# A change to a kernel

A Trainium2 kernel in raw Bass. Each change is traced through the code before it is run; then its result is given, and at the end why.

## The inputs

From the reference program:

~~~python
kernel_name = 'mk_seq_postln_d2_jaxref_r4_3b41f1'
~~~

The reference program's inputs, by name, type and shape:

~~~text
L0_attn_hidden_states: float32 [1, 4096, 256]
L0_attn_Wq: float32 [256, 256]
L0_attn_bq: float32 [256]
L0_attn_Wk: float32 [256, 256]
L0_attn_bk: float32 [256]
L0_attn_Wv: float32 [256, 256]
L0_attn_bv: float32 [256]
L0_ffn_Wg: float32 [256, 8]
L0_ffn_Wu: float32 [8, 256, 512]
L0_ffn_Wd: float32 [8, 512, 256]
L0_ffn_W1: float32 [256, 512]
L0_ffn_W2: float32 [512, 256]
L1_attn_Wk: float32 [256, 256]
L1_attn_Wv: float32 [256, 256]
L1_attn_Wr: float32 [256, 256]
L1_attn_Wo: float32 [256, 256]
L1_attn_time_decay: float32 [256]
L1_attn_time_first: float32 [256]
L1_attn_mixer_scale: float32 [256]
L1_attn_Wfc: float32 [1024, 256]
L1_attn_Wmlp: float32 [256, 1024]
L1_attn_mlp_scale: float32 [256]
L1_ffn_Wg: float32 [256, 8]
L1_ffn_bg: float32 [8]
L1_ffn_W1: float32 [8, 256, 1024]
L1_ffn_W2: float32 [8, 256, 1024]
L1_ffn_W3: float32 [8, 1024, 256]
~~~

## The kernel

This version passes the check below. Parts that the changes do not touch are left out, as marked.

~~~python
from contextlib import ExitStack
import concourse.bass as bass
from concourse import mybir
F32 = mybir.dt.float32
F32R = mybir.dt.float32r
I32 = mybir.dt.int32
U32 = mybir.dt.uint32
ALU = mybir.AluOpType
ACT = mybir.ActivationFunctionType
AX = mybir.AxisListType
P = 128
T = 4096
D = 256
KD = D // P
TT = T // P
GRP = 512
NGRP = T // GRP
GT = GRP // P
H, HD = 16, 16
BLK = 64
NBLK = T // BLK
PAIRS = H // 2
VW = HD + 1
E = 8
# ... lines 25 to 28 left out
class Mem:
    def __init__(self, nc, ctx, tag):
        self.nc, self.ctx, self.tag = nc, ctx, tag
    def sb(self, name, shape, dt=F32):
        return self.ctx.enter_context(self.nc.sbuf_tensor(f"{self.tag}_{name}", shape, dt))
    def ps(self, name, shape, dt=F32):
        return self.ctx.enter_context(self.nc.psum_tensor(f"{self.tag}_{name}", shape, dt))
    def sem(self, name):
        sem = self.nc.alloc_semaphore(f"{self.tag}_{name}")
        taken.append(sem)
        return sem
# ... lines 40 to 45 left out
def project_qkv(nc, hsT, WqT, bq, WkT, bk, WvT, bv, qk_d, v_d):
    with ExitStack() as ctx:
# ... lines 48 to 56 left out
        part = [m.sb(f"part{i}", [P, 2, GRP], F32R) for i in range(2)]
# ... lines 58 to 60 left out
        weights_in, ones_set, scaled = m.sem("weights_in"), m.sem("ones_set"), m.sem("scaled")
# ... lines 62 to 71 left out
        def _(sp):
# ... lines 73 to 80 left out
            with sp.Fori(0, NGRP // 2) as i:
                for s in range(2):
                    sp.wait_ge(x_low, 2 * i)
                    sp.dma_start(x[s][:, :, :], src[:, :, bass.ds(i * 2 * GRP + s * GRP, GRP)]).then_inc(x_in[s], 16)
# ... lines 85 to 109 left out
        def _(dve):
            nc.vector.memset(v[:, :, :, :, HD:VW], 1.0).then_inc(ones_set, 1)
# ... lines 112 to 121 left out
            def finish(i):
                for j in range(4):
# ... lines 124 to 126 left out
                    nc.vector.tensor_copy(part[s][:, 0, :], whole[:, s, :]).then_inc(high_done, 1)
# ... lines 128 to 131 left out
                    nc.vector.tensor_tensor(
                        v[:, :, bass.ds(4 * i + j, 1), :, 0:HD].rearrange("p h t a d -> p (h t) a d"),
                        v_ps[s][:, :].rearrange("p (a h d) -> p h a d", a=2, d=HD),
                        bv_row[:, :].rearrange("p (a h d) -> p h a d", a=2, d=HD), ALU.add).then_inc(v_copied, 1)
# ... lines 136 to 142 left out
        def _(pe):
            pe.wait_ge(w_low, 1)
            def project(i, s):
                pe.wait_ge(x_low, i + 1)
                products = [(k, *term) for k in range(KD) for term in TERMS]
                for j in range(4):
# ... lines 149 to 155 left out
                    for n, (k, xp, wp) in enumerate(products):
                        mm = nc.tensor.matmul(v_ps[j % 2][:, :], x_part[s][xp][:, k, j * P:(j + 1) * P], w_part[wp][:, 2, k, :],
                                              start=(n == 0), stop=(n == len(products) - 1))
                    mm.then_inc(v_done, 1)
            skewed(pe, 0, 0, project)
        @block.gpsimd
        def _(pool):
            dst = qk_d.rearrange("t h (g p) n -> p t h g n", p=P)
            pool.wait_ge(ones_set, 1)
            with pool.Fori(0, NGRP) as i:
                for j in range(4):
                    t, g = j // 2, j % 2
                    pool.wait_ge(low_done, 4 * i + j + 1)
                    pool.dma_start(dst[:, t, :, g, bass.ds(i * GRP, GRP)], part[j % 2][:, :, :].bitcast(F32)
                                   ).then_inc(part_out[j % 2], 16)
                pool.wait_ge(v_copied, GT * (i + 1))
                pool.dma_start(v_d.rearrange("h p t v -> p h t v")[:, :, bass.ds(i * GT, GT), :],
                               v[:, :, bass.ds(i * GT, GT), :, :].rearrange("p h t a v -> p h t (a v)")
                               ).then_inc(v_out, 16)
            pool.wait_ge(v_out, 16 * NGRP)
            for s in range(2):
                pool.wait_ge(part_out[s], 16 * 2 * NGRP)
def attend(nc, qk_d, v_d, ident, ctx_d, sums_d):
# ... lines 179 to 192 stand in the diff
        k = [m.sb(f"k{i}", [P, T + LOCAL], F32R) for i in range(2)]
# ... lines 194 to 249 stand in the diff
            own = k[b][0:MROW, (l - 1) * BLK:(l - 1) * BLK + LOCAL]
            rows, cols = own.ap
# ... lines 252 to 365 stand in the diff
                    return nc.tensor.matmul(o_ps[QG * j:QG * j + VW, x0:x1], tile[:, a * VW:(a + 1) * VW], source,
                                            start=start, stop=stop, skip_group_check=True)
# ... lines 368 to 521 stand in the diff
                    pool.dma_start(to[:, first:first + 4 * BLK * (DB - 1)].rearrange("f (n t) -> f n t", t=4 * BLK)[:, :, 0:P],
                                   raw[c][QG * (2 * two + a):QG * (2 * two + a + 1), 0:DB - 1, :][rows]
                                   ).then_inc(raw_out[c], 16)
                pool.dma_start(to[:, T - 3 * BLK:T - BLK], raw[c][QG * a:QG * (a + 1), DB - 1, :][rows]).then_inc(raw_out[c], 16)
# ... lines 526 to 551 stand in the diff
    return not isinstance(g, int) or g > n
def skewed(eng, first, last, step, start=2):
    for g in range(first, start):
        step(g, g % 2)
    with eng.Fori(start // 2, NGRP // 2 - 1) as i:
        step(2 * i, 0)
        step(2 * i + 1, 1)
    for g in range(NGRP - 2, NGRP + last):
        step(g, g % 2)
def exists(g):
    return not isinstance(g, int) or 0 <= g < NGRP
class Norm:
    def __init__(self, nc, m, x, ready, out_d, ident=None, xT=None, out_rows=scratch_rows):
        self.out_rows = out_rows
        self.nc, self.x, self.ready, self.out_d, self.ident, self.xT = nc, x, ready, out_d, ident, xT
        self.y = [m.sb(f"y{i}", [P, GT, D]) for i in range(2)]
        self.part = [m.sb(f"part{i}", [P, GT, 6]) for i in range(2)]
        self.mean_var = [m.sb(f"mean_var{i}", [P, GT, 2]) for i in range(2)]
        self.std = [m.sb(f"std{i}", [P, GT]) for i in range(2)]
        self.inv = [m.sb(f"inv{i}", [P, GT]) for i in range(2)]
        self.eps = m.sb("eps", [P, 1])
        self.bank = [m.ps(f"turn{k}", [P, GRP]) for k in range(KD)] if xT is not None else None
        self.eps_set, self.parted, self.aggregated, self.std_done, self.inv_done, self.normed = (
            m.sem(a) for a in ("eps_set", "parted", "aggregated", "std_done", "inv_done", "normed"))
        self.turned, self.copied, self.passed = m.sem("turned"), m.sem("copied"), m.sem("ln_passed")
# ... lines 577 to 579 left out
    def stats(self, dve, g, s):
        dve.wait_ge(self.ready, GT * (g + 1))
        for j in range(GT):
            self.nc.vector.bn_stats(self.part[s][:, j, :], self.x[s][:, j, :]).then_inc(self.parted, 1)
        dve.wait_ge(self.parted, GT * (g + 1))
        dve.sem_inc(self.passed, 1)
        for j in range(GT):
            self.nc.vector.bn_aggr(self.mean_var[s][:, j, :], self.part[s][:, j, :]).then_inc(self.aggregated, 1)
# ... lines 588 to 594 left out
    def apply(self, dve, g, s):
        dve.wait_ge(self.std_done, g + 1)
        self.nc.vector.reciprocal(self.inv[s][:, :], self.std[s][:, :]).then_inc(self.inv_done, 1)
        if beyond(g, 1):
            dve.wait_ge(self.stored[s], 16 * (g // 2))
            if self.xT is not None:
                dve.wait_ge(self.turned, KD * (g - 1))
# ... lines 602 to 605 left out
    def turn(self, pe, g, s):
        pe.wait_ge(self.normed, GT * (g + 1))
        for k in range(KD):
            if beyond(g, 0):
                pe.wait_ge(self.copied, KD * (g - 1) + k + 1)
            for j in range(GT):
                mm = self.nc.tensor.transpose(self.bank[k][:, j * P:(j + 1) * P], self.y[s][:, j, k * P:(k + 1) * P],
                                              self.ident[:, :])
            mm.then_inc(self.turned, 1)
    def copy(self, act, g, s):
        for k in range(KD):
            act.wait_ge(self.turned, KD * g + k + 1)
            self.nc.scalar.copy(self.xT[:, k, bass.ds(g * GRP, GRP)], self.bank[k][:, :]).then_inc(self.copied, 1)
    def store(self, sp, g, s):
        sp.wait_ge(self.normed, GT * (g + 1))
        sp.dma_start(self.out_rows(self.out_d, g), self.y[s][:, :, :]).then_inc(self.stored[s], 16)
# ... lines 622 to 624 left out
def merge_heads(nc, hs, ctx_d, sums_d, ident, out_d, xT):
    with ExitStack() as ctx:
# ... lines 627 to 655 left out
        def _(pe):
            def bring(g, s):
                pe.wait_ge(in_[s], 48 * (g // 2 + 1))
                for j in range(GT):
                    if beyond(g, 0):
                        pe.wait_ge(multiplied, GT * (g - 1) + j + 1)
                    cols = slice(j * P, (j + 1) * P)
                    for k in range(KD):
                        nc.tensor.transpose(ps[j][:, k * P:(k + 1) * P], c[s][:, k, cols], ident[:, :])
                    nc.tensor.transpose(ps[j][:, D:D + H], z[s][:, cols], ident[0:H, 0:H]).then_inc(brought, 1)
# ... lines 666 to 696 left out
        def _(pool):
            def step(g, s):
                if beyond(g, 1):
                    pool.wait_ge(norm.normed, GT * (g - 1))
                for j in range(GT):
                    pool.wait_ge(multiplied, GT * g + j + 1)
                    nc.gpsimd.tensor_tensor(x[s][:, j, :], scaled[j][:, :], hidden[s][:, j, :], ALU.add).then_inc(added, 1)
# ... lines 704 to 712 left out
def combine(nc, x_d, y_d, weight, out_d):
    with ExitStack() as ctx:
# ... lines 715 to 717 left out
        first, summed = m.sem("first"), m.sem("summed")
# ... lines 719 to 742 left out
        def _(act):
            def step(g, s):
                if exists(g):
                    norm.root(act, g, s)
                if exists(g + 2):
                    if beyond(g, -1):
                        act.wait_ge(summed, GT * (g + 1))
                    for a in range(2):
                        act.dma_start(y[s][:, a, :, :], scratch_rows(y_d[a * T:(a + 1) * T, :], g + 2)).then_inc(y_in[s], 16)
            skewed(act, -2, 0, step)
def gather_pairs(nc, pool, g, s, pos, y_d, y, row_no, y_in, numbered, summed, passed):
    pool.wait_ge(y_in[s], 16 * 2 * GT * (g // 2))
    nc.gpsimd.tensor_copy(row_no[s][:, :, :], pos[:, :, bass.ds(g * GT, GT)]).then_inc(numbered, 1)
# ... lines 756 to 774 left out
def route(nc, tag, xT, Wg, bg, ident, upto, capacity, weight, pos, table, tile_expert, prefetch, shared=None):
# ... lines 776 to 781 left out
    with ExitStack() as ctx:
# ... lines 783 to 786 left out
        S = [P, E, TT]
        value, low, hit, cand = (m.sb(a, S) for a in ("value", "low", "hit", "cand"))
        expo = cand
        one = [m.sb(f"one{a}", S) for a in range(2)]
# ... lines 791 to 795 left out
        tiles, end, base = m.sb("tiles", [P, E]), m.sb("end", [P, E]), m.sb("base", [P, E])
# ... lines 797 to 808 left out
        nothing = m.sb("nothing", [P, P], F32R)
# ... lines 810 to 830 left out
        wg_in, row_done, row_copied, turned, logits_in = (m.sem("wg_in"), m.sem("row_done"), m.sem("row_copied"),
                                                          m.sem("turned"), m.sem("logits_in"))
        step, exp_in, exp_done, labels_in, counted = m.sem("step"), m.sem("exp_in"), m.sem("exp_done"), m.sem("labels_in"), m.sem("counted")
        iotas, made, placed = m.sem("iotas"), m.sem("made"), m.sem("placed")
        NW = 16 * (1 + (bg is not None))
        passed = m.sem("passed")
# ... lines 837 to 863 left out
        def _(pe):
# ... lines 865 to 881 left out
            def counts_of_labels():
                pe.wait_ge(labels_in, 1)
                flat = labels[:, :, :].rearrange("p e t -> p (e t)")
                nc.tensor.matmul(count_ps[:, 1, :], ones[:, :], flat, start=True, stop=True)
                nc.tensor.matmul(count_ps[:, 0, :], upto[:, :], flat, start=True, stop=True).then_inc(counted, 1)
                nc.tensor.matmul(table_ps[:, :, :].rearrange("p a n -> p (a n)"), nothing[:, :], nothing[:, 0:SIDES * NT],
                                 start=True, stop=False,
                                 skip_group_check=True)
            def burst(q):
                for r in range(RING):
                    pe.wait_ge(made, RING * q + r + 1)
                    nc.tensor.matmul(table_ps[:, r % SIDES, :], in_slot[r][:, :], in_tile[r][:, :], start=False, stop=False,
                                     skip_group_check=True).then_inc(placed, 1)
# ... lines 895 to 937 left out
            nc.tensor.matmul(table_ps[:, :, :].rearrange("p a n -> p (a n)"), nothing[:, :], nothing[:, 0:SIDES * NT],
                             start=False, stop=True,
                             skip_group_check=True).then_inc(placed, 1)
        @block.scalar
        def _(act):
# ... lines 943 to 972 left out
            def take(g, s):
                for j in range(GT):
                    act.wait_ge(y_done, GT * g + j + 1)
                    if beyond(g, 0):
                        act.wait_ge(summed, GT * (g - 1) + j + 1)
                    nc.scalar.copy(product[:, j, :], y_ps[j % 2][:, :]).then_inc(y_copied, 1)
# ... lines 979 to 994 left out
        def _(pool):
# ... lines 996 to 998 left out
            def add(g, s):
                pool.wait_ge(x_in[s], 16 * (g // 2 + 1))
                for j in range(GT):
                    pool.wait_ge(y_copied, GT * g + j + 1)
                    nc.gpsimd.tensor_tensor(y[s][:, j, :], product[:, j, :], y[s][:, j, :], ALU.add).then_inc(summed, 1)
# ... lines 1004 to 1138 left out
def experts_gelu(nc, x_d, wu, wd, w_in, ident, table, tile_expert, y_d):
# ... lines 1140 to 1143 left out
    with ExitStack() as ctx:
# ... lines 1145 to 1160 left out
        passed = m.sem("passed")
# ... lines 1162 to 1187 left out
        def _(pe):
# ... lines 1189 to 1219 left out
            def one(n, s):
                turn_h(n, s % 2)
                if not (isinstance(n, int) and n + 1 >= NT):
                    up(n + 1, (s + 1) % 2)
                if not (isinstance(n, int) and n + 2 >= NT):
                    turn_x(n + 2, (s + 2) % XS)
                down(n, s % 2)
# ... lines 1227 to 1285 left out
def experts_silu(nc, x_d, W1, W2, W3, w12, w3, w_in, ident, table, capacity, y_d):
# ... lines 1287 to 1289 left out
    CT = capacity // P
    HALF = capacity // 2
    AHEAD, RING = 2, 4
    with ExitStack() as ctx:
# ... lines 1294 to 1312 left out
        UNITS = 2 * KF
        passed = m.sem("passed")
# ... lines 1315 to 1369 left out
        def _(pe):
            def turn(e, s, j):
                if j == 0:
                    pe.wait_ge(x_in[s], 16 * CT * (e // 2 + 1))
                if beyond(e, 0) or j > 1:
                    pe.wait_ge(x_low, CT * e + j - 1)
                for k in range(KD):
                    mm = nc.tensor.transpose(x_ps[(s + j) % 2][:, k, :], x[s][:, j, k * P:(k + 1) * P], ident[:, :])
                mm.then_inc(x_turned, 1)
            def up(e, s, f):
# ... lines 1380 to 1382 left out
                for u in (2 * f, 2 * f + 1):
                    rows = slice(u % 2 * HALF, (u % 2 + 1) * HALF)
# ... lines 1385 to 1518 left out
        part = [m.sb(f"part{i}", [P, GT, 6]) for i in range(2)]
# ... lines 1520 to 1531 left out
        last = [m.sb(f"last{c}", [P, 1]) for c in range(KD)]
# ... lines 1533 to 1535 left out
        o_ps = [m.ps(f"o_ps{i}", [P, D]) for i in range(2)]
# ... lines 1537 to 1541 left out
        first, summed, numbered, passed, eps_set, parted, aggregated, std_done, inv_done, q1_done, q_done = (m.sem(a) for a in (
            "first", "summed", "numbered", "passed", "eps_set", "parted", "aggregated", "std_done", "inv_done", "q1_done", "q_done"))
# ... lines 1544 to 1760 left out
            def add(g, s):
                dve.wait_ge(normed, GT * (g + 1))
                if beyond(g, 1):
                    for used in (squared, paired, n2_done):
                        dve.wait_ge(used, GT * (g - 1))
                for j in range(GT):
                    dve.wait_ge(o_done, GT * g + j + 1)
                    nc.vector.tensor_tensor(x2[s][:, j, :], o_ps[j % 2][:, :], tile(x, g, j), ALU.add).then_inc(added, 1)
# ... lines 1769 to 1940 left out
            def add(g, s):
                if beyond(g, 1):
                    dve.wait_ge(norm.normed, GT * (g - 1))
                for j in range(GT):
                    dve.wait_ge(y_done, GT * g + j + 1)
                    nc.vector.tensor_tensor(out[s][:, j, :], y_ps[j % 2][:, :],
                                            x[:, bass.ds(g * GT + j, 1), :].rearrange("p a d -> p (a d)"),
                                            ALU.add).then_inc(summed, 1)
# ... lines 1949 to 1976 left out
    rows = [scratch(f"rows{i}", T, D) for i in range(2)]
    part = scratch("part", T, D)
# ... lines 1979 to 1981 left out
        ident, upto = m.sb("ident", [P, P]), m.sb("upto", [P, P])
# ... lines 1983 to 2058 left out
~~~

## The check

Each version is built for the chip and then run in the instruction-level simulator with its race detector on. The run must end, and the outputs must be finite and agree with the reference within bounds. A version can fail by a data race, a semaphore race, a deadlock, NaN or inf, wrong values, a read of memory that it has not written, or a refusal by the build. The simulator fills memory that was never written with NaN and refuses most reads of bytes that still belong to an earlier tile.

## Change 1, to the kernel above

~~~diff
--- before.py
+++ after.py
@@ -179,14 +179,14 @@
     FULL = 8
     DB = NBLK // 4
     STEPS = FULL + DB
-    UNITS = NBLK - 2 + 16
-    LEAD = 2
+    LEAD = 4
     ROWS, MROW = 97, 96
     CHUNKS = 4
     CB = NBLK // CHUNKS
     CT = T // CHUNKS
     LOCAL = 3 * BLK
     QG = 32
+    OUTS = DB + 1
     with ExitStack() as ctx:
         m = Mem(nc, ctx, "att")
         q = [m.sb(f"q{i}", [P, NBLK, 2 * BLK], F32R) for i in range(2)]
@@ -194,56 +194,65 @@
         kg = [m.sb(f"kg{i}", [P, 2 * BLK], F32R) for i in range(2)]
         v = [m.sb(f"v{i}", [P, TT, 2 * VW]) for i in range(2)]
         vg = [m.sb(f"vg{i}", [P, 3, 2 * VW]) for i in range(2)]
-        neg_max = m.sb("neg_max", [P, NBLK])
-        chunk_max = m.sb("chunk_max", [P, 2, 8])
+        neg_max = [m.sb(f"neg_max{i}", [P, NBLK]) for i in range(2)]
+        chunk_max = [m.sb(f"chunk_max{i}", [P, 2, 8]) for i in range(2)]
         max_row = m.sb("max_row", [NBLK, P], F32R)
         prob_f = [m.sb(f"prob_f{i}", [P, 8, P]) for i in range(2)]
         prob_g = [m.sb(f"prob_g{i}", [P, 4, P]) for i in range(2)]
         prob_b = [m.sb(f"prob_b{i}", [P, 2, 4, P]) for i in range(2)]
         raw = [m.sb(f"raw{i}", [P, DB, 2 * BLK]) for i in range(2)]
         raw_f = [m.sb(f"raw_f{i}", [2 * QG, 2 * BLK]) for i in range(2)]
+        halves = m.sb("halves", [P, 2 * BLK])
+        fold = m.sb("fold", [P, 2 * QG])
         m_ps = [m.ps(f"m_ps{i}", [P, 512]) for i in range(2)]
         g_ps = m.ps("g_ps", [P, 4, P])
         b_ps = [m.ps(f"b_ps{i}", [P, 2, 4, P]) for i in range(2)]
         o_ps = m.ps("o_ps", [P, 512])
         qk_in = [m.sem(f"qk_in{c}") for c in range(CHUNKS)]
         probs_cleared, o_cleared = m.sem("probs_cleared"), m.sem("o_cleared")
-        kg_in, v_in, cleared, ones_set = m.sem("kg_in"), m.sem("v_in"), m.sem("cleared"), m.sem("ones_set")
-        globals_ready = m.sem("globals_ready")
+        kg_in, v_in, ones_set = m.sem("kg_in"), m.sem("v_in"), m.sem("ones_set")
+        cleared = [m.sem(f"cleared{i}") for i in range(2)]
+        vg_cleared, globals_copied = m.sem("vg_cleared"), m.sem("globals_copied")
         m_done, m_reduced, max_ready = m.sem("m_done"), m.sem("m_reduced"), m.sem("max_ready")
         row_turned, row_ready, row_in = m.sem("row_turned"), m.sem("row_ready"), m.sem("row_in")
         g_done, g_exp = m.sem("g_done"), m.sem("g_exp")
         s_done, exp_done, pv_done, o_out = m.sem("s_done"), m.sem("exp_done"), m.sem("pv_done"), m.sem("o_out")
         raw_out = [m.sem(f"raw_out{i}") for i in range(2)]
-        passed, padded = m.sem("passed"), m.sem("padded")
+        padded = m.sem("padded")
         NOUT = 16
+        COPIES = 5
         block = ctx.enter_context(nc.Block())
-        def rounds(eng, one):
-            one(0, None, 0)
-            with eng.Fori(0, PAIRS // 2 - 1) as j:
-                one(2 * j + 1, 2 * j, 1)
-                one(2 * j + 2, 2 * j + 1, 0)
-            one(PAIRS - 1, PAIRS - 2, 1)
-            one(None, PAIRS - 1, 0)
         def blocks_of(n):
             return 4 if n < DB - 1 else 2
-        def m_units(s):
-            return [4 * s + i for i in range(blocks_of(s))] if s < DB else [2 * s + 30, 2 * s + 31]
-        def m_stream(p, b):
-            steps = [] if p is None else [(p, b, s) for s in range(LEAD, STEPS)]
-            if p is not None and b_next(p):
-                steps += [(p + 1, 1 - b, s) for s in range(LEAD)]
+        def plan():
+            bands, stretches = iter(range(1, NBLK - 1)), iter(range(16))
+            steps = []
+            for n in range(STEPS):
+                kinds = "bbbb" if LEAD <= n < LEAD + FULL else "bcb"
+                taken_now = [(kind, next(bands if kind == "b" else stretches, None)) for kind in kinds]
+                steps.append([u for u in taken_now if u[1] is not None])
             return steps
-        def b_next(p):
-            return not (isinstance(p, int) and p == PAIRS - 1)
+        M = plan()
+        UNITS = sum(len(units) for units in M)
+        FIRST = [sum(len(units) for units in M[:n]) for n in range(STEPS)]
+        def maxima_of(p, i):
+            if p is None:
+                return None
+            if i < STEPS - LEAD:
+                return p, i + LEAD
+            return (p + 1, i - (STEPS - LEAD)) if p + 1 < PAIRS else None
+        def steps():
+            for r in range(PAIRS + 1):
+                for i in range(STEPS):
+                    yield r if r < PAIRS else None, r - 1 if r > 0 else None, i
         qk = qk_d.rearrange("t h (a f) n -> t h a f n", a=2)
         def head(p, t, h, a):
             return qk[t, h, a, bass.ds(p * HD, HD), :]
-        def load_queries(eng, p, b, c):
+        def load_queries(eng, p, c):
             for a in range(2):
                 for i, h in enumerate((0, 0, 1)):
                     r = 48 * a + 16 * i
-                    eng.dma_start(q[b][r:r + HD, c * CB:(c + 1) * CB, a * BLK:(a + 1) * BLK].bitcast(F32),
+                    eng.dma_start(q[p % 2][r:r + HD, c * CB:(c + 1) * CB, a * BLK:(a + 1) * BLK].bitcast(F32),
                                   head(p, 0, h, a)[:, c * CT:(c + 1) * CT].rearrange("f (l t) -> f l t", t=BLK)
                                   ).then_inc(qk_in[c], 16)
         def local_and_global(b, l):
@@ -252,114 +261,112 @@
             return bass.AP(own.tensor, own.offset, [list(rows), [T - (l - 1) * BLK, 2], list(cols)])
         @block.sync
         def _(sp):
-            def load_globals(p, b):
+            def load_globals(p):
                 for a in range(2):
                     for i, h in enumerate((0, 1, 0)):
                         r = 48 * a + 16 * i
-                        sp.dma_start(k[b][r:r + HD, T:T + 2 * BLK].rearrange("f (g t) -> f g t", g=2).bitcast(F32),
+                        sp.dma_start(k[p % 2][r:r + HD, T:T + 2 * BLK].rearrange("f (g t) -> f g t", g=2).bitcast(F32),
                                      head(p, 1, h, a).rearrange("f (l t) -> f l t", t=BLK)[:, 0:NBLK:NBLK - 1, :]
                                      ).then_inc(kg_in, 16)
-            def load_keys(p, b, c):
+            def load_keys(p, c):
                 for a in range(2):
                     for i, h in enumerate((0, 1, 0)):
                         r = 48 * a + 16 * i
-                        sp.dma_start(k[b][r:r + HD, c * CT:(c + 1) * CT].bitcast(F32),
+                        sp.dma_start(k[p % 2][r:r + HD, c * CT:(c + 1) * CT].bitcast(F32),
                                      head(p, 1, h, a)[:, c * CT:(c + 1) * CT]).then_inc(qk_in[c], 16)
-            def load_values(p, b):
-                vp = v_d[bass.ds(p, 1)].rearrange("h p t v -> (h p) t v")
-                sp.dma_start(v[b][:, :, :], vp).then_inc(v_in, 16)
+            def load_values(p):
+                sp.dma_start(v[p % 2][:, :, :], v_d[p]).then_inc(v_in, 16)
             for p in range(2):
-                sp.wait_ge(ones_set, p + 1)
                 if p > 0:
                     sp.wait_ge(kg_in, 96 * p)
-                load_globals(p, p)
+                load_globals(p)
                 for c in range(CHUNKS):
                     if p > 0:
                         sp.wait_ge(qk_in[c], 192 * p)
-                    load_keys(p, p, c)
+                    load_keys(p, c)
                     if p > 0:
-                        sp.wait_ge(cleared, CHUNKS * p + c + 1)
-                        load_queries(sp, p, p, c)
+                        sp.wait_ge(cleared[1], c + 1)
+                        load_queries(sp, p, c)
                 if p > 0:
                     sp.wait_ge(v_in, 16 * p)
-                load_values(p, p)
-            def refill(p, b):
-                sp.wait_ge(kg_in, 96 * (p + 1))
-                sp.sem_inc(passed, 1)
-                load_globals(p + 1, 1 - b)
+                load_values(p)
+            for p in range(2, PAIRS):
+                sp.wait_ge(m_reduced, UNITS * (p - 1))
+                sp.wait_ge(globals_copied, COPIES * (p - 1))
+                sp.wait_ge(kg_in, 96 * p)
+                load_globals(p)
                 for c in range(CHUNKS):
-                    sp.wait_ge(s_done, (p - 1) * STEPS + FULL + min(CB // 4 * (c + 1), DB))
-                    sp.sem_inc(passed, 1)
-                    sp.wait_ge(qk_in[c], 192 * (p + 1))
-                    sp.sem_inc(passed, 1)
-                    load_keys(p + 1, 1 - b, c)
-                    load_queries(sp, p + 1, 1 - b, c)
-                sp.wait_ge(pv_done, p * STEPS)
-                sp.sem_inc(passed, 1)
-                sp.wait_ge(v_in, 16 * (p + 1))
-                sp.sem_inc(passed, 1)
-                load_values(p + 1, 1 - b)
-            with sp.Fori(0, PAIRS // 2 - 1) as j:
-                for r in range(2):
-                    sp.wait_ge(globals_ready, 2 * j + 1 + r)
-                    sp.sem_inc(passed, 1)
-                    refill(2 * j + 1 + r, (1 + r) % 2)
+                    sp.wait_ge(s_done, (p - 2) * STEPS + FULL + min(CB // 4 * (c + 1), DB))
+                    sp.wait_ge(qk_in[c], 192 * p)
+                    load_keys(p, c)
+                    load_queries(sp, p, c)
+                sp.wait_ge(pv_done, (p - 1) * STEPS)
+                sp.wait_ge(v_in, 16 * p)
+                load_values(p)
         @block.tensor
         def _(pe):
-            def maxima(p, b, s):
-                if s == 0:
+            seen = set()
+            def maxima(p, n, part):
+                if n == 0 and part == 0:
                     pe.wait_ge(kg_in, 96 * (p + 1))
-                    pe.wait_ge(row_ready, p)
-                for c in range(CHUNKS):
-                    if s < DB and (4 * s + 5) // CB == c and (s == 0 or (4 * s + 1) // CB < c):
+                kind, x = M[n][part]
+                chunks = (x // CB, (x + 1) // CB) if kind == "b" else ((0, NBLK - 1)[x // 8] // CB, x % 8 // 2)
+                for c in chunks:
+                    if (p, c) not in seen:
+                        seen.add((p, c))
                         pe.wait_ge(qk_in[c], 192 * (p + 1))
-                for u in m_units(s):
-                    pe.wait_ge(m_reduced, p * UNITS + max(u - 1, 0))
-                    bank = m_ps[u % 2]
-                    if u < NBLK - 2:
-                        l = 1 + u
-                        nc.tensor.matmul(bank[:, 0:2 * LOCAL].rearrange("p (a n) -> p a n", a=2), q[b][0:MROW, l, :],
-                                         local_and_global(b, l), start=True, stop=True).then_inc(m_done, 1)
-                    else:
-                        f = u - (NBLK - 2)
-                        l, chunk = (0 if f < 8 else NBLK - 1), f % 8
-                        nc.tensor.matmul(bank[:, :], q[b][0:MROW, l, :], k[b][0:MROW, chunk * 512:(chunk + 1) * 512],
-                                         start=True, stop=True).then_inc(m_done, 1)
-            def turn(p):
-                pe.wait_ge(max_ready, p + 1)
-                pe.sem_inc(passed, 1)
-                nc.tensor.transpose(m_ps[0][0:NBLK, 0:P], neg_max[:, :], ident[:, :]).then_inc(row_turned, 1)
-            def keys(c, l):
-                return k[c][0:ROWS, l * BLK:(l + 2) * BLK]
-            def scores(e, c, s):
-                if s == 0:
+                u = p * UNITS + FIRST[n] + part
+                if u >= 2:
+                    pe.wait_ge(m_reduced, u - 1)
+                bank, b = m_ps[u % 2], p % 2
+                if kind == "b":
+                    nc.tensor.matmul(bank[:, 0:2 * LOCAL].rearrange("p (a n) -> p a n", a=2), q[b][0:MROW, x, :],
+                                     local_and_global(b, x), start=True, stop=True).then_inc(m_done, 1)
+                else:
+                    l, stretch = (0, NBLK - 1)[x // 8], x % 8
+                    nc.tensor.matmul(bank[:, :], q[b][0:MROW, l, :], k[b][0:MROW, stretch * 512:(stretch + 1) * 512],
+                                     start=True, stop=True).then_inc(m_done, 1)
+            def keys(b, l):
+                return k[b][0:ROWS, l * BLK:(l + 2) * BLK]
+            def scores(e, s, part):
+                b, g = e % 2, e * STEPS + s
+                if s == 0 and part == 0:
                     pe.wait_ge(row_in, 16 * (e + 1))
-                if s == FULL:
-                    pe.wait_ge(globals_ready, e + 1)
+                if s == FULL and part == 0:
+                    pe.wait_ge(globals_copied, COPIES * (e + 1))
                 if s < FULL:
-                    pe.wait_ge(exp_done, e * STEPS + max(s - 1, 0))
+                    if part == 0 and g >= 2:
+                        pe.wait_ge(exp_done, g - 1)
                     flat = b_ps[s % 2][:, :, :, :].rearrange("p a l t -> p (a l t)")
-                    for i in range(4):
-                        mm = nc.tensor.matmul(flat[:, 2 * i * P:2 * (i + 1) * P], keys(c, 8 * s + 2 * i),
-                                              q[c][0:ROWS, 0:NBLK:NBLK - 1, :], start=True, stop=True)
-                    mm.then_inc(s_done, 1)
+                    for i in ((0,), (1, 2), (3,))[part]:
+                        mm = nc.tensor.matmul(flat[:, 2 * i * P:2 * (i + 1) * P], keys(b, 8 * s + 2 * i),
+                                              q[b][0:ROWS, 0:NBLK:NBLK - 1, :], start=True, stop=True)
+                    if part == 2:
+                        mm.then_inc(s_done, 1)
                     return
                 n = s - FULL
                 l0, nb = 1 + 4 * n, blocks_of(n)
-                pe.wait_ge(g_exp, e * DB + n)
-                nc.tensor.matmul(g_ps[:, 0:nb, :], kg[c][0:ROWS, :], q[c][0:ROWS, l0:l0 + nb, :],
-                                 start=True, stop=True).then_inc(g_done, 1)
-                pe.wait_ge(exp_done, e * STEPS + s - 1)
                 both = b_ps[s % 2][:, :, :, :]
-                mm = nc.tensor.matmul(both[:, 0, 0:nb, :], keys(c, l0 + 1), q[c][0:ROWS, l0:l0 + nb, :],
-                                      start=True, stop=True)
-                mm = nc.tensor.matmul(both[:, 1, 1:4:2, :], keys(c, l0 - 1), q[c][0:ROWS, l0:l0 + 2, :],
-                                      start=True, stop=True)
-                if nb == 4:
-                    mm = nc.tensor.matmul(both[:, 1, 0:3:2, :], keys(c, l0 + 3), q[c][0:ROWS, l0 + 2:l0 + 4, :],
+                if part == 0:
+                    pe.wait_ge(g_exp, e * DB + n)
+                    nc.tensor.matmul(g_ps[:, 0:nb, :], kg[b][0:ROWS, :], q[b][0:ROWS, l0:l0 + nb, :],
+                                     start=True, stop=True).then_inc(g_done, 1)
+                elif part == 1:
+                    pe.wait_ge(exp_done, g - 1)
+                    nc.tensor.matmul(both[:, 0, 0:nb, :], keys(b, l0 + 1), q[b][0:ROWS, l0:l0 + nb, :],
+                                     start=True, stop=True)
+                else:
+                    mm = nc.tensor.matmul(both[:, 1, 1:4:2, :], keys(b, l0 - 1), q[b][0:ROWS, l0:l0 + 2, :],
                                           start=True, stop=True)
-                mm.then_inc(s_done, 1)
-            def values(e, c, s):
+                    if nb == 4:
+                        mm = nc.tensor.matmul(both[:, 1, 0:3:2, :], keys(b, l0 + 3), q[b][0:ROWS, l0 + 2:l0 + 4, :],
+                                              start=True, stop=True)
+                    mm.then_inc(s_done, 1)
+            def turn(p):
+                pe.wait_ge(max_ready, p + 1)
+                nc.tensor.transpose(o_ps[0:NBLK, 2 * P:3 * P], neg_max[p % 2][:, :], ident[:, :]).then_inc(row_turned, 1)
+            def values(e, s, turned=None):
+                b = e % 2
                 pe.wait_ge(exp_done, e * STEPS + s + 1)
                 def take(j, x0, x1, tile, source, start, stop):
                     a = j % 2
@@ -368,154 +375,172 @@
                 if s < FULL:
                     if s == 0:
                         pe.wait_ge(v_in, 16 * (e + 1))
-                        pe.wait_ge(o_out, e * (DB + 1))
+                        pe.wait_ge(o_out, e * OUTS)
                     for i in range(4):
                         t = 4 * s + i
                         for a in range(2):
-                            mm = take(a, 0, P, v[c][:, t, :],
-                                      prob_f[s % 2][:, 2 * i:2 * i + 2, a * BLK:(a + 1) * BLK], t == 0, t == TT - 1)
+                            mm = take(2 * (i % 2) + a, 0, P, v[b][:, t, :],
+                                      prob_f[s % 2][:, 2 * i:2 * i + 2, a * BLK:(a + 1) * BLK], t < 2, t >= TT - 2)
                     mm.then_inc(pv_done, 1)
                     return
                 n = s - FULL
                 x = n % 2
-                pe.wait_ge(o_out, e * (DB + 1) + n + 1)
+                pe.wait_ge(o_out, e * OUTS + n + 1)
+                if turned is not None:
+                    turn(turned)
                 groups = range(blocks_of(n))
                 for j in groups:
                     two, cols = 2 * (j // 2), slice((j % 2) * BLK, (j % 2 + 1) * BLK)
                     first, second = ((1, 0) if n == 0 and j < 2 else (0, 2) if n == DB - 1 else (0, 0))
                     if first == second:
-                        take(j, 0, P, vg[c][:, 0, :], prob_g[x][:, two:two + 2, cols], True, False)
+                        take(j, 0, P, vg[b][:, 0, :], prob_g[x][:, two:two + 2, cols], True, False)
                     else:
-                        take(j, 0, BLK, vg[c][:, first, :], prob_g[x][:, two, cols], True, False)
-                        take(j, BLK, P, vg[c][:, second, :], prob_g[x][:, two + 1, cols], False, False)
+                        take(j, 0, BLK, vg[b][:, first, :], prob_g[x][:, two, cols], True, False)
+                        take(j, BLK, P, vg[b][:, second, :], prob_g[x][:, two + 1, cols], False, False)
                 for r in range(2):
                     for j in groups:
                         cols = slice((j % 2) * BLK, (j % 2 + 1) * BLK)
                         pr = prob_b[x][:, :, :, cols]
                         source = ((pr[:, 1, 1:4:2, :], pr[:, 0, 0:2, :]), (pr[:, 0, 2:4, :], pr[:, 1, 0:3:2, :]))[j // 2][r]
-                        mm = take(j, 0, P, v[c][:, 2 * n + j // 2 + r, :], source, False, r == 1)
+                        mm = take(j, 0, P, v[b][:, 2 * n + j // 2 + r, :], source, False, r == 1)
+                if n == 0:
+                    mm = nc.tensor.matmul(o_ps[0:2 * QG, P:2 * P], fold[:, :], halves[:, :], start=True, stop=True,
+                                          skip_group_check=True)
                 mm.then_inc(pv_done, 1)
-            def one(p, e, b):
-                ms = m_stream(p, b)
-                for s in range(STEPS):
-                    if e is not None:
-                        scores(e, 1 - b, s)
-                    if p is not None and s == STEPS - LEAD:
-                        if e is not None:
-                            values(e, 1 - b, s - 1)
-                        turn(p)
-                    if s < len(ms):
-                        maxima(*ms[s])
-                    if e is not None and s > 0 and (p is None or s != STEPS - LEAD):
-                        values(e, 1 - b, s - 1)
-                if e is not None:
-                    values(e, 1 - b, STEPS - 1)
             pe.wait_ge(padded, 2)
-            pe.wait_ge(o_cleared, 1)
-            for s in range(LEAD):
-                maxima(0, 0, s)
-            rounds(pe, one)
+            for n in range(LEAD):
+                for part in range(len(M[n])):
+                    maxima(0, n, part)
+            last = None
+            for p, e, i in steps():
+                ms = maxima_of(p, i)
+                for part in range(4):
+                    if ms is not None and part < len(M[ms[1]]):
+                        maxima(*ms, part)
+                    if e is not None and part < 3:
+                        scores(e, i, part)
+                turned = p if p is not None and i == STEPS - LEAD else None
+                if last is not None:
+                    values(*last, turned)
+                elif turned is not None:
+                    pe.wait_ge(o_cleared, 1)
+                    turn(turned)
+                last = (e, i) if e is not None else None
+            values(*last)
         @block.scalar
         def _(act):
-            def one(p, e, b):
+            for c in range(CHUNKS):
+                act.wait_ge(cleared[0], c + 1)
+                load_queries(act, 0, c)
+            act.wait_ge(probs_cleared, 1)
+            for p, e, s in steps():
                 if e is None:
-                    return
-                for s in range(STEPS):
-                    x = s % 2
-                    if s < FULL:
-                        act.wait_ge(s_done, e * STEPS + s + 1)
-                        act.wait_ge(pv_done, e * STEPS + max(s - 1, 0))
-                        ins = nc.scalar.activation(prob_f[x][:, :, :].rearrange("p l t -> p (l t)"),
-                                                   b_ps[x][:, :, :, :].rearrange("p a l t -> p (a l t)"), ACT.Exp)
-                    else:
-                        n = s - FULL
-                        nb = blocks_of(n)
-                        act.wait_ge(g_done, e * DB + n + 1)
-                        act.wait_ge(pv_done, e * STEPS + s - 1)
-                        nc.scalar.activation(prob_g[x][:, 0:nb, :], g_ps[:, 0:nb, :], ACT.Exp).then_inc(g_exp, 1)
-                        act.wait_ge(s_done, e * STEPS + s + 1)
-                        own, tiles = (slice(1, 3), slice(0, 2)) if nb == 4 else (slice(1, 2), slice(0, 2))
-                        nc.scalar.activation(prob_b[x][:, :, own, :], b_ps[x][:, :, own, :], ACT.Exp)
-                        upper = slice(0, 2) if nb == 4 else slice(1, 2)
-                        lower = slice(0, 2) if nb == 4 else slice(0, 1)
-                        nc.scalar.activation(prob_b[x][BLK:P, upper, 3, :], b_ps[x][BLK:P, upper, 3, :], ACT.Exp)
-                        ins = nc.scalar.activation(prob_b[x][0:BLK, lower, 0, :], b_ps[x][0:BLK, lower, 0, :], ACT.Exp)
-                    ins.then_inc(exp_done, 1)
-            for c in range(CHUNKS):
-                act.wait_ge(cleared, c + 1)
-                load_queries(act, 0, 0, c)
-            act.wait_ge(probs_cleared, 1)
-            rounds(act, one)
+                    continue
+                x, g = s % 2, e * STEPS + s
+                if s < FULL:
+                    act.wait_ge(s_done, g + 1)
+                    if g >= 2:
+                        act.wait_ge(pv_done, g - 1)
+                    ins = nc.scalar.activation(prob_f[x][:, :, :].rearrange("p l t -> p (l t)"),
+                                               b_ps[x][:, :, :, :].rearrange("p a l t -> p (a l t)"), ACT.Exp)
+                else:
+                    n = s - FULL
+                    nb = blocks_of(n)
+                    act.wait_ge(g_done, e * DB + n + 1)
+                    act.wait_ge(pv_done, g - 1)
+                    nc.scalar.activation(prob_g[x][:, 0:nb, :], g_ps[:, 0:nb, :], ACT.Exp).then_inc(g_exp, 1)
+                    act.wait_ge(s_done, g + 1)
+                    own, tiles = (slice(1, 3), slice(0, 2)) if nb == 4 else (slice(1, 2), slice(0, 2))
+                    nc.scalar.activation(prob_b[x][:, :, own, :], b_ps[x][:, :, own, :], ACT.Exp)
+                    upper = slice(0, 2) if nb == 4 else slice(1, 2)
+                    lower = slice(0, 2) if nb == 4 else slice(0, 1)
+                    nc.scalar.activation(prob_b[x][BLK:P, upper, 3, :], b_ps[x][BLK:P, upper, 3, :], ACT.Exp)
+                    ins = nc.scalar.activation(prob_b[x][0:BLK, lower, 0, :], b_ps[x][0:BLK, lower, 0, :], ACT.Exp)
+                ins.then_inc(exp_done, 1)
         @block.vector
         def _(dve):
-            for b in range(2):
-                for c in range(CHUNKS):
-                    nc.vector.memset(q[b][:, c * CB:(c + 1) * CB, :].bitcast(U32), 0).then_inc(cleared, 1)
+            for c in range(CHUNKS):
+                nc.vector.memset(q[0][:, c * CB:(c + 1) * CB, :].bitcast(U32), 0).then_inc(cleared[0], 1)
+            nc.vector.tensor_tensor(fold[:, :], ident[:, 0:2 * QG], ident[:, 2 * QG:P], ALU.add)
             nc.vector.memset(o_ps[:, :], 0.0).then_inc(o_cleared, 1)
             for b in range(2):
-                nc.vector.memset(vg[b][:, :, :].bitcast(U32), 0)
-            def maximum(p, s):
-                if s == 0:
-                    dve.wait_ge(row_turned, p)
-                for u in m_units(s):
-                    dve.wait_ge(m_done, p * UNITS + u + 1)
-                    if u < NBLK - 2:
-                        l = 1 + u
-                        ins = nc.vector.tensor_reduce(neg_max[:, l:l + 1], m_ps[u % 2][:, 0:LOCAL + 2 * BLK], AX.X,
-                                                      ALU.max, negate=True)
-                    else:
-                        f = u - (NBLK - 2)
-                        ins = nc.vector.tensor_reduce(chunk_max[:, f // 8, f % 8:f % 8 + 1], m_ps[u % 2][:, :],
-                                                      AX.X, ALU.max)
-                    ins.then_inc(m_reduced, 1)
-            def close(p, b):
+                ins = nc.vector.memset(vg[b][:, :, :].bitcast(U32), 0)
+            ins.then_inc(vg_cleared, 1)
+            def maximum(p, n, part):
+                kind, x = M[n][part]
+                u = p * UNITS + FIRST[n] + part
+                dve.wait_ge(m_done, u + 1)
+                if kind == "b":
+                    if n == 0 and part == 0 and p >= 2:
+                        dve.wait_ge(row_turned, p - 1)
+                    ins = nc.vector.tensor_reduce(neg_max[p % 2][:, x:x + 1], m_ps[u % 2][:, 0:LOCAL + 2 * BLK], AX.X,
+                                                  ALU.max, negate=True)
+                else:
+                    ins = nc.vector.tensor_reduce(chunk_max[p % 2][:, x // 8, x % 8:x % 8 + 1], m_ps[u % 2][:, :], AX.X, ALU.max)
+                ins.then_inc(m_reduced, 1)
+            def close(p):
                 dve.wait_ge(m_reduced, (p + 1) * UNITS)
                 for i, l in enumerate((0, NBLK - 1)):
-                    ins = nc.vector.tensor_reduce(neg_max[:, l:l + 1], chunk_max[:, i, :], AX.X, ALU.max, negate=True)
+                    ins = nc.vector.tensor_reduce(neg_max[p % 2][:, l:l + 1], chunk_max[p % 2][:, i, :], AX.X, ALU.max, negate=True)
                 ins.then_inc(max_ready, 1)
+            def take_row(p, e):
                 dve.wait_ge(row_turned, p + 1)
-                dve.wait_ge(row_in, 16 * p)
-                nc.vector.tensor_copy(max_row[:, :], m_ps[0][0:NBLK, 0:P]).then_inc(row_ready, 1)
-                if not isinstance(p, int) or p > 0:
-                    dve.wait_ge(pv_done, (p - 1) * STEPS)
-                nc.vector.tensor_copy(kg[b][0:ROWS, :], k[b][0:ROWS, T:T + 2 * BLK].bitcast(F32))
-                dve.wait_ge(v_in, 16 * (p + 1))
-                nc.vector.tensor_copy(vg[b][0:BLK, 0, :], v[b][0:BLK, 0, :])
-                nc.vector.tensor_copy(vg[b][0:BLK, 2, :], v[b][0:BLK, 0, :])
-                nc.vector.tensor_copy(vg[b][BLK:P, 0, :], v[b][BLK:P, TT - 1, :])
-                nc.vector.tensor_copy(vg[b][BLK:P, 1, :], v[b][BLK:P, TT - 1, :]).then_inc(globals_ready, 1)
-            def out(e, c, s):
+                if e is not None:
+                    dve.wait_ge(pv_done, e * STEPS + STEPS - LEAD)
+                if p > 0:
+                    dve.wait_ge(row_in, 16 * p)
+                nc.vector.tensor_copy(max_row[:, :], o_ps[0:NBLK, 2 * P:3 * P]).then_inc(row_ready, 1)
+            def out(e, s):
                 if s < FULL - 1:
                     return
+                dve.wait_ge(pv_done, e * STEPS + s + 1)
                 if s == FULL - 1:
-                    if not isinstance(e, int) or e > 0:
-                        dve.wait_ge(raw_out[c], 16 * NOUT * (e // 2))
-                    dve.wait_ge(pv_done, e * STEPS + s + 1)
-                    ins = nc.vector.tensor_copy(raw_f[c][:, :], o_ps[0:2 * QG, 0:P])
+                    ins = nc.vector.tensor_copy(halves[:, :], o_ps[:, 0:P])
                 else:
                     n = s - FULL
                     rows = slice(0, QG * blocks_of(n))
-                    dve.wait_ge(pv_done, e * STEPS + s + 1)
-                    ins = nc.vector.tensor_copy(raw[c][rows, n, :], o_ps[rows, 0:P])
+                    if n == 0:
+                        if e >= 2:
+                            dve.wait_ge(raw_out[e % 2], 16 * NOUT * (e // 2))
+                        nc.vector.tensor_copy(raw_f[e % 2][:, :], o_ps[0:2 * QG, P:2 * P])
+                    ins = nc.vector.tensor_copy(raw[e % 2][rows, n, :], o_ps[rows, 0:P])
                 ins.then_inc(o_out, 1)
-            def one(p, e, b):
-                ms = m_stream(p, b)
-                for s in range(STEPS):
-                    if s < len(ms):
-                        maximum(ms[s][0], ms[s][2])
-                    if e is not None and s > 0:
-                        out(e, 1 - b, s - 1)
-                    if s < len(ms) and ms[s][2] == STEPS - 1:
-                        close(*ms[s][0:2])
-                if e is not None:
-                    out(e, 1 - b, STEPS - 1)
-            for s in range(LEAD):
-                maximum(0, s)
-            rounds(dve, one)
+            for n in range(LEAD):
+                for part in range(len(M[n])):
+                    maximum(0, n, part)
+            last = None
+            for p, e, i in steps():
+                ms = maxima_of(p, i)
+                if p is not None and i == STEPS - LEAD:
+                    close(p)
+                units = range(len(M[ms[1]])) if ms is not None else range(0)
+                for part in units[:1]:
+                    maximum(*ms, part)
+                if p is not None and i == STEPS - LEAD + 1:
+                    take_row(p, e)
+                if last is not None:
+                    out(*last)
+                for part in units[1:]:
+                    maximum(*ms, part)
+                last = (e, i) if e is not None else None
+            out(PAIRS - 1, STEPS - 1)
         @block.gpsimd
         def _(pool):
             heads = ctx_d.rearrange("(a f) n -> a f n", a=2)
             sums = sums_d.rearrange("(a f) n -> a f n", a=2)
+            def copy_globals(p):
+                b = p % 2
+                pool.wait_ge(kg_in, 96 * (p + 1))
+                if p > 0:
+                    pool.wait_ge(globals_copied, COPIES * p)
+                if p > 1:
+                    pool.wait_ge(pv_done, (p - 1) * STEPS)
+                nc.gpsimd.tensor_copy(kg[b][0:ROWS, :], k[b][0:ROWS, T:T + 2 * BLK].bitcast(F32)).then_inc(globals_copied, 1)
+                pool.wait_ge(v_in, 16 * (p + 1))
+                copies = ((slice(0, BLK), 0, 0), (slice(0, BLK), 2, 0), (slice(BLK, P), 0, TT - 1), (slice(BLK, P), 1, TT - 1))
+                for i, (rows, to, tile) in enumerate(copies):
+                    pool.wait_ge(globals_copied, COPIES * p + i + 1)
+                    nc.gpsimd.tensor_copy(vg[b][rows, to, :], v[b][rows, tile, :]).then_inc(globals_copied, 1)
             def store(c, to, a, rows):
                 for two in range(2):
                     first = BLK + two * P
@@ -526,26 +551,30 @@
                 pool.dma_start(to.rearrange("f (l t) -> f l t", t=BLK)[:, 0:NBLK:NBLK - 1, :],
                                raw_f[c][QG * a:QG * (a + 1), :][rows].rearrange("f (l t) -> f l t", t=BLK)
                                ).then_inc(raw_out[c], 16)
-            def one(p, e, b):
-                if p is not None:
-                    pool.wait_ge(row_ready, p + 1)
-                    pool.sem_inc(passed, 1)
-                    pool.dma_start(q[b][MROW:MROW + 1, :, :].rearrange("p l t -> p (l t)").bitcast(F32),
-                                   max_row[:, :].bitcast(F32)).then_inc(row_in, 16)
-                if e is not None:
-                    pool.wait_ge(o_out, (e + 1) * (DB + 1))
-                    for a in range(2):
-                        store(1 - b, heads[a, bass.ds(e * HD, HD)], a, slice(0, HD))
-                        store(1 - b, sums[a, bass.ds(e, 1)], a, slice(HD, VW))
+            def store_pair(e):
+                pool.wait_ge(o_out, (e + 1) * OUTS)
+                for a in range(2):
+                    store(e % 2, heads[a, bass.ds(e * HD, HD)], a, slice(0, HD))
+                    store(e % 2, sums[a, bass.ds(e, 1)], a, slice(HD, VW))
+            for b in range(2):
+                nc.gpsimd.memset(k[b][0:MROW, T + 2 * BLK:T + LOCAL].bitcast(F32), 0.0).then_inc(padded, 1)
             for b in range(2):
                 nc.gpsimd.memset(k[b][MROW:ROWS, :].bitcast(F32), 1.0).then_inc(ones_set, 1)
+            for c in range(CHUNKS):
+                nc.gpsimd.memset(q[1][0:MROW, c * CB:(c + 1) * CB, :].bitcast(U32), 0).then_inc(cleared[1], 1)
             pool.wait_ge(ones_set, 2)
-            for b in range(2):
-                nc.gpsimd.memset(k[b][0:MROW, T + 2 * BLK:T + LOCAL].bitcast(F32), 0.0).then_inc(padded, 1)
-            pool.wait_ge(padded, 2)
             nc.gpsimd.memset(prob_b[0][:, :, :, :], 0.0)
             nc.gpsimd.memset(prob_b[1][:, :, :, :], 0.0).then_inc(probs_cleared, 1)
-            rounds(pool, one)
+            pool.wait_ge(vg_cleared, 1)
+            for p in range(PAIRS):
+                copy_globals(p)
+                if p >= 2:
+                    store_pair(p - 2)
+                pool.wait_ge(row_ready, p + 1)
+                pool.dma_start(q[p % 2][MROW:MROW + 1, :, :].rearrange("p l t -> p (l t)").bitcast(F32),
+                               max_row[:, :].bitcast(F32)).then_inc(row_in, 16)
+            for e in (PAIRS - 2, PAIRS - 1):
+                store_pair(e)
             for c in range(2):
                 pool.wait_ge(raw_out[c], 16 * NOUT * PAIRS // 2)
 def beyond(g, n):
~~~

### Trace

**Step 1. The hunks.**
- Constants: `LEAD` 2→4, `OUTS = DB + 1` = 17; `UNITS` is now computed.
- Buffers: `neg_max` and `chunk_max` are doubled; `halves` and `fold` are new. Semaphores `cleared[2]`, `vg_cleared` and `globals_copied` are new; `globals_ready` and `passed` go.
- `plan`, `maxima_of`, `steps` replace the loops with unrolled code.
- sync: loads for p = 2..7 have new waits; the `ones_set` wait goes.
- tensor: maxima interleave with score parts; the transpose of `neg_max` moves from `m_ps[0]` to `o_ps[0:64, 256:384]`; full-row PV uses four quadrants and a `fold` matmul into `o_ps[0:64, 128:256]`.
- scalar: same exponentials, unrolled.
- vector: `close` is split from `take_row`; `halves` is copied.
- gpsimd: takes the global copies, clears `q[1]`, and reorders stores.

**Step 2. The plan.** STEPS = 24. Steps 0–3 take `bcb` (8 bands, 4 stretches), 4–11 take `bbbb` (32 bands), 12–22 take `bcb` (22 bands, 11 stretches), and step 23 has one stretch. That gives 62 + 16 = 78 = `UNITS`. Does a band read an unloaded chunk? Band 16 reads block 15, whose chunk 0 is already in `seen`, and bands rise, so `(x // CB, (x + 1) // CB)` covers each read. Stretch x reads chunk `x % 8 // 2` and the query block's chunk, both waited for.

**Step 3. PSUM and operands.** `m_ps` has 2 banks, `g_ps` 1, the two `b_ps` 4, `o_ps` 1: eight. SBUF growth is small. The new GpSimd operands (`kg`, `vg`, `v`, `q[1]`) are all SBUF. `fold` adds two SBUF slices that both start at partition 0. `v_d[p]` is a static index.

**Step 4. Refill of k, q, v.** For p = 2, can a chunk be overwritten while pair 0 uses it? Chunk 0 waits `s_done` ≥ 0 + 8 + 4 = 12, so band steps n = 0..3 have ended; n = 4 begins at block 16. Chunk 3 waits for 24. `m_reduced` ≥ 78 covers the maxima of pair 0, and `globals_copied` ≥ 5 covers the global columns. `load_values` waits `pv_done` ≥ 24. For p = 7 the values are `s_done` 120 + …, `m_reduced` 468, `pv_done` 144, in the same relation. The ones row is partition 96, outside the loads' rows 0–95, so the removed wait guarded no bytes here; PE gets the ones through `ones_set` ≥ 2 on pool, then the row DMA and `row_in`.

**Step 5. Global copies.** Pool waits `kg_in`, `v_in`, `vg_cleared` and, for p > 1, `pv_done` ≥ 24(p − 1), so pair p − 2 has stopped reading `kg` and `vg`. PE waits `globals_copied` ≥ 5(e + 1) at s = 8. Each copy waits for the one before. No cycle: pool's row DMA for p needs `row_ready`, which DVE reaches in round p without anything later from pool.

**Step 6. Doubled maxima.** For pair 2, the first band waits `row_turned` ≥ 1, which is pair 0's transpose, so `neg_max[0]` is free. `close(p)` waits for all 78(p + 1) reductions.

**Step 7. Fold arithmetic.** Tiles t = 0, 1 start quadrants 0–1 and 2–3, and t = 30, 31 stop them. `halves` takes all 128 rows; rows 17–31 of each quadrant hold the memset zero. `fold` adds rows c and c + 64, which joins quadrants 0 with 2 and 1 with 3. The fold matmul's `start=True` comes after the n = 0 chains are finished, and clears bits, not data. PE waits `o_out` ≥ 17e + 1 before it, which is the `halves` copy. `raw_f` is rewritten only after `raw_out` ≥ 256·(e // 2), one pair's sixteen stores. This holds.

**Step 8. The transposed row in `o_ps`.** `turn` writes columns 256:384 and PV writes columns 0:128 of the same 2 KiB bank; both touch quadrants 0 and 1. Trip p = 1, e = 0. At i = 20, PE runs `values(0, 19, 1)`: it waits `o_out` ≥ 12, transposes, does PV for n = 11, and `pv_done` becomes 20. DVE at i = 20 runs `close(1)`, one maximum, then `out(0, 19)`, which raises `o_out` to 13 (s = 7 gives 1, s = 8 gives 2, s = 19 gives 13), then two more maxima.

At i = 21, DVE reduces the first unit u0, then runs `take_row(1, 0)`. That waits `row_turned` ≥ 2, `pv_done` ≥ 20 and `row_in` ≥ 16, and reads `o_ps[0:NBLK, 2 * P:3 * P]`. The `pv_done` wait keeps the read behind n = 11. What keeps n = 12 behind the read?

**Step 9. Following PE at i = 21.** `values(0, 20)` has n = 12 and waits `exp_done` ≥ 21 and `o_out` ≥ 0 + 12 + 1 = 13. The latter was met by `out(0, 19)`, before `take_row` in DVE's order. The other candidate is the maxima before it. The three units of i = 21 wait `m_reduced` ≥ u − 1, so the last, u0 + 2, needs units up to u0 reduced. u0 is reduced before `take_row`; u0 + 1 is reduced only after it, and PE does not need that yet. `exp_done` comes from ACT, which waits on `s_done`, `g_done` and `pv_done`; none passes through `take_row`. `row_ready` feeds pool and `row_in`, which PE waits for only at the next pair's s = 0.

So PE may write PV of n = 12 into `o_ps` while DVE reads the turned row in the same bank and quadrants. The Trainium skill's "PSUM — Partial Sum Buffer" says a TensorE write and a VectorE read in one bank × quadrant collide even at disjoint columns, and must be ordered by semaphore. The columns differ, so only the bank makes this a fault.

**Step 10. Does it recur, and is it tight?** Rounds p = 1..7 have it. Round 0 does not: the first `values` follows `scores(0, 0)`, which waits `row_in` ≥ 16 and so follows `take_row(0, None)`. In time, PE still has unit u0 + 2 and the last score part to run after u0's reduction, while DVE's read begins at once; actual overlap is possible rather than certain. The missing order, however, does not depend on the schedule.

**Step 11. Remaining places.** `g_ps` is guarded by `g_exp`, `b_ps` by `exp_done` ≥ g − 1, and the `prob` buffers by `pv_done` ≥ g − 1. `max_row` is guarded by `row_in` ≥ 16p. The `o_ps` memset is ordered by `o_cleared`, then later PE work.

**Step 12. Weighing.** No cycle, wrong index or unwritten read appeared. The one fault is the unordered sharing of the `o_ps` bank between `take_row` and PV of n = 12, from pair 1 on. If bank order is checked, the expected failure is a data race of the bank-conflict kind; if only bytes or actual overlap count, the version would pass.

Verdict before the run: it fails with a data race (chance of passing: 42 in 100).

### Result

The version failed with a data race.

~~~text
PsumBankConflict: PSUM bank conflict (core 0): PE WRITE(att_o_ps) and the earlier DVE READ(att_o_ps) both use PSUM bank 7, partitions 0-31, and nothing orders them: the earlier instruction is DVE instruction #296 and engine PE is only synchronized with DVE instructions through #295.
Prior Instruction I-7730 : DVE TensorCopy wait:S[att_row_in]>=16 out=[dt.float32r@att_max_row_set:[[128, 64], [1, 128]]] in=[dt.float32@att_o_ps_set+256:[[512, 64], [1, 128]]]  update:S[att_row_ready]++1
Current Instruction I-2181 :  PE Matmult wait:S[att_o_out]>=13 out=[dt.float32@att_o_ps_set:[[512, 17], [1, 128]]] in=[dt.float32@att_prob_g0_set:[[512, 128], [128, 2], [1, 64]], dt.float32@att_vg0_set:[[102, 128], [1, 17]]] start_tensor_calc=True stop_tensor_calc=False tile_size=(128, 32) tile_position=(0, 0) 
~~~

## Trying a fix

Step 9 found it: the reader waiting `att_row_in` >= 16 is `take_row(1, 0)`, DVE #296; the Matmult with `att_o_out` >= 13 is pair 0's n = 12. PE's knowledge ends at #295. PE must wait for `row_ready`, which the copy itself raises.

~~~diff
--- before.py
+++ after.py
@@ -422,4 +422,6 @@
                 turned = p if p is not None and i == STEPS - LEAD else None
                 if last is not None:
+                    if p is not None and i == STEPS - LEAD + 1:
+                        pe.wait_ge(row_ready, p + 1)
                     values(*last, turned)
                 elif turned is not None:
~~~

At i = 21 the n = 12 products now follow `take_row`'s copy in rounds 1 to 7; round 0 has no values then. The copy needs the earlier transpose, `pv_done` at 24e + 20, `row_in` at 16p and PE's first unit of that step, all issued before the new wait, so no cycle closes. The next increment needs a later transpose, so the count is safe. The remaining risk is a fault in later rounds that the stop hid. Chance of passing: 86 in 100.

The patched version deadlocked.

~~~text
DeadlockException: Deadlock detected!
simulate(): machine quiescent with 20 timeline(s) still parked — deadlock:
  core 0 I-1126: parked on SemWait { wait: SyncWait { sync_type: semaphore, id: 142, ant_name: Some("att_pv_done"), wait_mode: sem_ge_imm, wait_value: Some(24), wait_reg: None }, receive_overhead_ns: 0 }
  core 0 I-2259: parked on DeviceAcquire { device: Engine { engine: PE, component: WAIT_STAGE }, role: OTHER, parts: DeviceParts { mask: 65535, mode: 0 } }
  core 0 I-2259: parked on SemWait { wait: SyncWait { sync_type: semaphore, id: 133, ant_name: Some("att_m_reduced"), wait_mode: sem_ge_imm, wait_value: Some(170), wait_reg: None }, receive_overhead_ns: 29 }
  core 0 I-2261: parked on DeviceAcquire { device: Engine { engine: PE, component: WAIT_STAGE }, role: OTHER, parts: DeviceParts { mask: 65535, mode: 0 } }
[cut]
~~~

### A second try, on top of the first

The race is gone, and a deadlock that it hid shows; the new `row_ready` wait takes no part in it. The cut list parks PE on `att_m_reduced` >= 170, hence u = 171 = 2 * 78 + 15: pair 2's n = 4, part 3, at i = 0 of round 2. Units through 169, part 1, must be reduced first. DVE there runs part 0, then `out(0, 23)`, which waits `pv_done` >= 24, as one parked wait reads, though its engine is not shown; only then comes part 1. PE reaches `values(0, 23)` only after part 3: a cycle. The change's `units[:1]` split suits three units, not the four of `bbbb`; from i = 1 to 7 `out` returns early. DVE must reduce two units before `out`, which needs nothing from it.

~~~diff
--- before.py
+++ after.py
@@ -517,5 +517,5 @@
                     close(p)
                 units = range(len(M[ms[1]])) if ms is not None else range(0)
-                for part in units[:1]:
+                for part in units[:2]:
                     maximum(*ms, part)
                 if p is not None and i == STEPS - LEAD + 1:
@@ -523,5 +523,5 @@
                 if last is not None:
                     out(*last)
-                for part in units[1:]:
+                for part in units[2:]:
                     maximum(*ms, part)
                 last = (e, i) if e is not None else None
~~~

Part 3 now finds part 1 reduced before DVE waits for `pv_done`, so PE reaches `values`. Parts 0 and 1 need only earlier reductions, and three-unit steps need only part 0, so they stay free of a cycle. At i = 21 `take_row` follows two units, both issued by PE before its `row_ready` wait. Unit order and all counts stay. Rounds 2 to 8 run for the first time and may hide another fault. Chance of passing: 85 in 100.

The patched version passed the check.

The run confirms both mends together: the race and the deadlock are gone in the simulator; the patched version was not run on a chip. The second patch had no run without the first. It is a cure. PE now waits for the row's read, and `units[:2]` puts a second reduction before `out` at most steps, though just i = 0 of rounds 2 to 7 needs it. "Rounds 2 to 8 run for the first time": round 2 had already begun in the deadlocked run. "At i = 21 `take_row` follows two units" holds for rounds 1 to 6; in round 7 there is no unit at that step.

## Why change 1 failed

The rule, in the Trainium skill's "PSUM — Partial Sum Buffer", is that engines need ordering per bank × quadrant, not just per byte. The older kernel turned into `m_ps[0]`, with `pe.wait_ge(row_ready, p)` before the next maxima.

The second rule: no engine may wait for work that its partner issues only after needing a later step of that engine. The older DVE code reduced all of a step's units before `out`.

By the skill page a real overlap on a chip raises `PSUM_COLLISION` and can corrupt the read; whether these two overlap there is not run.

The trace in hindsight. The forecast was right, by the reported cause, but the version held a second fault. Step 9 decided the first: `o_out` ≥ 13 was met by `out(0, 19)`, issued before `take_row`, and the maxima reach only u0.

Step 12's "No cycle", and with it "The one fault", is false: at i = 0 of round 2 the fourth unit and `out(0, 23)` wait on each other through PE and DVE. Step 2 counted the four units of `bbbb`, and no step followed them against the `units[:1]` split.

Step 10 overreaches in its timing: "PE still has unit u0 + 2" is claimed for rounds 1 to 7, but for p = 7 `maxima_of(7, 21)` is None, so that round has no such unit and PE lacks even that link. The fault stands there too.

The first result settles step 12's doubt: the checker counts bank and quadrant, not only bytes. Steps 8 to 10, which find the race, rest on no left-out lines; step 7 takes `ident` to be the identity, and the lines that fill it are left out.

To carry over. When a change moves a transpose or other result into unused columns of a PSUM bank whose same quadrants another chain writes, check that some wait, direct or through other engines, holds that chain's next write until the other engine's read has completed; the read's own increment is enough. Where two engines interleave units with other work, follow the step with the most units through both orders, at the first round in which all the work is present.
